# Shorten both ends of the run: initial node loads split over two DMA queues, and the last panel's PSUM result handled by two engines

A Trainium2 kernel in raw Bass, reviewed for correctness before it was run.

## The reference

~~~python
import numpy as np
import jax
import jax.numpy as jnp
def _softmax(x, axis=-1):
    return jax.nn.softmax(x, axis=axis)
def _gelu(x):
    return jax.nn.gelu(x, approximate=True)
def _silu(x):
    return jax.nn.silu(x)
def _sigmoid(x):
    return jax.nn.sigmoid(x)
def _layernorm(x, axis=-1, eps=1e-5):
    m = jnp.mean(x, axis=axis, keepdims=True)
    v = jnp.var(x, axis=axis, keepdims=True)
    return (x - m) / jnp.sqrt(v + eps)
def _scatter_add(tgt, idx, src, axis=0):
    return tgt.at[idx].add(src)
def _segment_sum(src, seg, n):
    return jax.ops.segment_sum(src, seg, n)
kernel_name = 'mk_adj_resnorm_d2_adj_128_c4228a'
def setup_inputs(seed: int = 0):
    np.random.seed(seed)
    _w = jnp.asarray
    def _rec_inputs():
        import jax
        import jax.numpy as jnp
        _gk = jax.random.key(seed)
        x = -0.000929 + 1 * jax.random.normal(jax.random.fold_in(_gk, 1), (8192, 128), jnp.float32)
        _w = (1.0 + jnp.arange(8192, dtype=jnp.float32)) ** -0.5
        _w = _w / _w.mean()
        _pij = jnp.clip(0.000976562 * _w[:, None] * _w[None, :], 0.0, 1.0)
        _a = jax.random.uniform(jax.random.fold_in(_gk, 2), (8192, 8192)) < _pij
        _a = jnp.logical_or(_a, jnp.eye(8192, dtype=bool))
        _af = _a.astype(jnp.float32)
        _af = _af * jax.random.uniform(jax.random.fold_in(_gk, 3), (8192, 8192), jnp.float32, 0.05, 1)
        adj = _af
        return x, adj
    x, adj = _rec_inputs()
    def _L0_gnn_setup():
        import jax, jax.numpy as jnp
        import numpy as np
        N = 8192
        H = 128
        key = jax.random.key(seed)
        k_x, k_A, k_W = jax.random.split(key, 3)
        x = jax.random.normal(k_x, (N, H), dtype=jnp.float32)
        A = jax.random.uniform(k_A, (N, N), dtype=jnp.float32)
        alpha = jnp.array([0.5], dtype=jnp.float32)
        bound = 1.0 / np.sqrt(H)
        W = jax.random.uniform(k_W, (H, H), dtype=jnp.float32, minval=-bound, maxval=bound)
        b = jnp.zeros((H,), dtype=jnp.float32)
        t = jnp.zeros((1,), dtype=jnp.float32)
        return {'t': t, 'x': x, 'A': A, 'alpha': alpha, 'W': W, 'b': b}
    _L0_gnn_all = _L0_gnn_setup()
    _L0_gnn_in = {k: v for k, v in _L0_gnn_all.items() if k in ('t', 'alpha', 'W', 'b', )}
    del _L0_gnn_all
    def _L1_gnn_setup():
        import jax, jax.numpy as jnp
        import numpy as np
        MIN_NORM = 1e-15
        PROJ_EPS = 1e-05
        C = 1.0
        def artanh(x):
            x = jnp.clip(x, -1.0 + 1e-07, 1.0 - 1e-07)
            return 0.5 * (jnp.log1p(x) - jnp.log1p(-x))
        def logmap0(p, c):
            sqrt_c = c ** 0.5
            norm = jnp.maximum(jnp.linalg.norm(p, axis=-1, keepdims=True), MIN_NORM)
            return p * (artanh(sqrt_c * norm) / (sqrt_c * norm))
        def expmap0(u, c):
            sqrt_c = c ** 0.5
            norm = jnp.maximum(jnp.linalg.norm(u, axis=-1, keepdims=True), MIN_NORM)
            return jnp.tanh(sqrt_c * norm) * u / (sqrt_c * norm)
        def proj(x, c):
            norm = jnp.maximum(jnp.linalg.norm(x, axis=-1, keepdims=True), MIN_NORM)
            maxnorm = (1.0 - PROJ_EPS) / c ** 0.5
            return jnp.where(norm > maxnorm, x / norm * maxnorm, x)
        def dense_att(x, adj, w, b):
            d = x.shape[-1]
            s_left = x @ w[:d]
            s_right = x @ w[d:]
            score = jax.nn.sigmoid(s_left[:, None] + s_right[None, :] + b[0])
            return adj * score
        key = jax.random.key(seed)
        k1, k2, k3, k4 = jax.random.split(key, 4)
        n, d = (8192, 128)
        x = jax.random.normal(k1, (n, d), jnp.float32) * 0.01
        adj = (jax.random.uniform(k2, (n, n), jnp.float32) < 0.005).astype(jnp.float32)
        std = 1.0 / np.sqrt(2 * d)
        w_par = jax.random.normal(k3, (2 * d,), jnp.float32) * std
        w_chi = jax.random.normal(k4, (2 * d,), jnp.float32) * std
        b_par = jnp.zeros((1,), jnp.float32)
        b_chi = jnp.zeros((1,), jnp.float32)
        return {'x': x, 'adj': adj, 'w_par': w_par, 'b_par': b_par, 'w_chi': w_chi, 'b_chi': b_chi}
    _L1_gnn_all = _L1_gnn_setup()
    _L1_gnn_in = {k: v for k, v in _L1_gnn_all.items() if k in ('w_par', 'b_par', 'w_chi', 'b_chi', )}
    del _L1_gnn_all
    return {
        "x": x,
        "adj": adj,
        "L0_gnn_t": _L0_gnn_in["t"],
        "L0_gnn_alpha": _L0_gnn_in["alpha"],
        "L0_gnn_W": _L0_gnn_in["W"],
        "L0_gnn_b": _L0_gnn_in["b"],
        "L1_gnn_w_par": _L1_gnn_in["w_par"],
        "L1_gnn_b_par": _L1_gnn_in["b_par"],
        "L1_gnn_w_chi": _L1_gnn_in["w_chi"],
        "L1_gnn_b_chi": _L1_gnn_in["b_chi"],
    }
def reference(x, adj, L0_gnn_t, L0_gnn_alpha, L0_gnn_W, L0_gnn_b, L1_gnn_w_par, L1_gnn_b_par, L1_gnn_w_chi, L1_gnn_b_chi):
    import jax
    import jax.numpy as jnp
    def _L0_gnn_ref(t, x, A, alpha, W, b):
        import jax, jax.numpy as jnp
        import numpy as np
        N = 8192
        H = 128
        a = alpha[0]
        A_prime = a * A
        diag = jnp.diagonal(A_prime) + (1.0 - a)
        A_prime = A_prime.at[jnp.arange(N), jnp.arange(N)].set(diag)
        out_degree = A_prime.sum(axis=1)
        inv_deg = jnp.where(out_degree == 0.0, 0.0, 1.0 / out_degree)
        x = inv_deg[:, None] * A_prime @ x
        x = x @ W.T + b
        return jax.nn.relu(x)
    def _L1_gnn_ref(x, adj, w_par, b_par, w_chi, b_chi):
        import jax, jax.numpy as jnp
        import numpy as np
        MIN_NORM = 1e-15
        PROJ_EPS = 1e-05
        C = 1.0
        def artanh(x):
            x = jnp.clip(x, -1.0 + 1e-07, 1.0 - 1e-07)
            return 0.5 * (jnp.log1p(x) - jnp.log1p(-x))
        def logmap0(p, c):
            sqrt_c = c ** 0.5
            norm = jnp.maximum(jnp.linalg.norm(p, axis=-1, keepdims=True), MIN_NORM)
            return p * (artanh(sqrt_c * norm) / (sqrt_c * norm))
        def expmap0(u, c):
            sqrt_c = c ** 0.5
            norm = jnp.maximum(jnp.linalg.norm(u, axis=-1, keepdims=True), MIN_NORM)
            return jnp.tanh(sqrt_c * norm) * u / (sqrt_c * norm)
        def proj(x, c):
            norm = jnp.maximum(jnp.linalg.norm(x, axis=-1, keepdims=True), MIN_NORM)
            maxnorm = (1.0 - PROJ_EPS) / c ** 0.5
            return jnp.where(norm > maxnorm, x / norm * maxnorm, x)
        def dense_att(x, adj, w, b):
            d = x.shape[-1]
            s_left = x @ w[:d]
            s_right = x @ w[d:]
            score = jax.nn.sigmoid(s_left[:, None] + s_right[None, :] + b[0])
            return adj * score
        x_tangent = logmap0(x, C)
        adj_att_par = dense_att(x_tangent, adj, w_par, b_par)
        adj_att_chi = dense_att(x_tangent, adj.T, w_chi, b_chi)
        support_t = adj_att_chi @ x_tangent + adj_att_par @ x_tangent
        return proj(expmap0(support_t, C), C)
    x = _layernorm(x + _L0_gnn_ref(L0_gnn_t, x, adj, L0_gnn_alpha, L0_gnn_W, L0_gnn_b), axis=-1)
    x = _layernorm(x + _L1_gnn_ref(x, adj, L1_gnn_w_par, L1_gnn_b_par, L1_gnn_w_chi, L1_gnn_b_chi), axis=-1)
    return x
_drawn_inputs = setup_inputs
def setup_inputs(seed=0):
    import zlib
    import numpy as np
    out = dict(_drawn_inputs(seed))
    spreads = {'L0_gnn_b': (0.0, 0.1)}
    factors = {'L1_gnn_w_par': 3.801, 'L1_gnn_w_chi': 4.306}
    for name, (base, spread) in spreads.items():
        noise = np.random.default_rng([zlib.crc32(name.encode()), seed]).standard_normal(out[name].shape)
        drawn = base * np.exp(spread * noise) if base else spread * noise
        out[name] = jnp.asarray(drawn.astype(out[name].dtype))
    for name, factor in factors.items():
        out[name] = (out[name] * factor).astype(out[name].dtype)
    return out
~~~

## The kernel before

This version passed the check below.

Parts that the change does not touch are left out, as marked.

~~~python
from contextlib import ExitStack
import concourse.bass as bass
from concourse import mybir
F32 = mybir.dt.float32
ALU = mybir.AluOpType
ACT = mybir.ActivationFunctionType
N = 8192
P = 128
D = 128
BP = 1024
NPAN = N // BP
TPP = BP // P
BANK = 512
GC = 512
GT = GC // P
NG = N // GC
TURNED = 0
LN_EPS = 1e-5
MIN_NORM = 1e-15
CLIP = 1.0 - 1e-7
MAXNORM = 1.0 - 1e-5
CH = 2 * BP
UPP = N // P
PPP = UPP // 2
PAIRS = NPAN * PPP
EARLY = 3
RING = 7
EXTRA = 3
CB = 3
KB = 3
SB = 3
PE_LAG = 2
(T_EVAC, T_FOLD, T_DEG, T_INV, T_LIN, T_RES, T_STATS, T_STD, T_TURN, T_XTT, T_LOGA, T_PRP, T_LN, T_FAC, T_XT, T_PRCR, T_ROWS,
 T_COPY, T_LOADL) = (0, 0, 1, 2, 4, 6, 7, 8, 8, 9, 9, 10, 10, 11, 12, 12, 14, 15, 17)
T_LOADX, T_SCALEX = 25, 29
T_UNITS = 14
T_OWN = 19
LATE_PE = {2: T_DEG, 6: T_LIN, 11: T_TURN, 16: T_PRP, 21: T_ROWS}
LATE_ACT = {14: T_STD, 17: T_XTT, 19: T_LN, 23: T_XT, 27: T_COPY}
LATE_DVE = {5: T_INV, 10: T_RES, 11: T_STATS, 15: T_LOGA, 20: T_FAC, 21: T_PRCR}
# ... lines 41 to 75 left out
UNIT_AT, UNIT, N_EARLY, GROUPS, ENDS = plan()
UNITS = len(UNIT)
GROUP_START = {0: 0} | {ENDS[k - 1] + 1: k for k in range(1, len(ENDS))}
LATE0 = N_EARLY
TURN = 4
BLOCK = [n for n in range(N_EARLY, UNITS) if UNIT[n][1] >= EARLY and UNIT[n][2] // TPP == UNIT[n][1]]
OWN = [n for i, n in enumerate(BLOCK) if i % TPP < TURN]
OWN_AT = {n: i for i, n in enumerate(OWN)}
BLOCK_AT = {n: i // TPP for i, n in enumerate(BLOCK)}
# ... lines 85 to 98 left out
FINALS = finals()
FIN_OF = {p: k for k, (p, _) in enumerate(FINALS)}
F_EVAC, F_SQUARE, F_NORMS, F_NORMS_SLOT, F_ROOT, F_FLOOR, F_INV, F_RSTD, F_SHIFT, F_TANH, F_MAPPED, F_INV2, F_SCALES, \
    F_NORM, F_TURN, F_SLOT, F_ADD, F_STATS, F_AGGR = 3, 4, 4, 6, 7, 8, 9, 9, 11, 12, 13, 14, 16, 14, 16, 18, 19, 20, 28
F_EPS = 30
F_STORE = 36
L_ROOT, L_RSTD, L_SHIFT, L_NORM = 34, 36, 37, 40
F_STEPS = 9
def f_steps(k, i):
    return k * F_STEPS + i
SLOT_TWO, SLOT_THREE = LATE0, LATE0 + 29
def slot_plan():
# ... lines 111 to 114 left out
    uses = []
    for n in range(UNITS):
        if n in starts:
            uses.append(starts[n] + (n,))
        uses.append(("unit", n, n))
    uses += [("norms", len(FINALS) - 1, UNITS), ("final", len(FINALS) - 1, UNITS)]
    last = 2
    for kind, i, n in uses:
# ... lines 123 to 132 left out
SLOT_OF_UNIT, SLOT_OF_NORMS, SLOT_OF_FINAL = slot_plan()
ROWS_GONE = max(k for k, (p, _, a) in enumerate(GROUPS) if p == 2 and a < NPAN - 1)
def load_plan():
# ... lines 136 to 140 left out
    late = len(kinds)
    for c in range((N_EARLY + 1) // 2, UNITS // 2):
        if 2 * c not in BLOCK_AT:
            kinds += [("nat", c), ("trn", c)]
# ... lines 145 to 159 left out
LOADS = load_plan()
LOAD_OF = {(kind, j): (e, c) for kind, j, e, _, c in LOADS}
# ... lines 162 to 177 left out
ROWS_OF = row_plan()
# ... lines 179 to 195 left out
EVAC_AT_PAIR, EVAC_AT_UNIT = evac_plan()
ADDED = [sum(p < EARLY and p < a < NPAN - 1 for p, _, a in GROUPS[:k]) for k in range(len(GROUPS))]
ADDED_ALL = ADDED[-1]
ROW_LOAD_AT = {}
# ... lines 200 to 202 left out
MORE = LATE0 + 16
# ... lines 204 to 208 left out
APART = {n for n in range(MORE + 8, UNITS) if n % 8 == 2 and n not in OWN_AT}
SUMS = [n + 1 - sum(m in APART for m in range(n + 1)) for n in range(UNITS)]
LAST_OF_EARLY = {ENDS[k]: k for k, (p, _, a) in enumerate(GROUPS) if p < EARLY and a == NPAN - 1}
GROUP_OF_FINAL = [max(k for k, (q, _, _) in enumerate(GROUPS) if q == p) for p, _ in FINALS]
def adj_resnorm_kernel(nc, x_g, xT, g_blk, a_blk, WT, b_row, alpha, w_par, b_par, w_chi, b_chi, out):
    with ExitStack() as ctx:
        def sb(name, shape):
            return ctx.enter_context(nc.sbuf_tensor(name, shape, F32))
        def sem(name):
            return ctx.enter_context(nc.semaphore(name))
        ring = sb("ring", [P, RING * CH])
        xA = sb("xA", [P, N])
        xtA = sb("xtA", [P, N])
        acc = sb("acc", [P, EARLY * BP])
# ... lines 223 to 253 left out
        s_n, s_nm, s_th, s_rn, s_s1, s_n2, s_s, s_sd, s_rs, s_mb, s_fac, s_e = [fs[:, k, :] for k in range(12)]
        uT = dsum[:, 0:BP]
        sqT = dsum[:, BP:2 * BP]
        x1f = [yb, res]
        def entry(e):
            if e == RING + EXTRA:
                return scores[:, 2, :, :].rearrange("p k c -> p (k c)")
            return ring[:, e * CH:(e + 1) * CH] if e < RING else xA[:, (e - RING) * CH:(e - RING + 1) * CH]
        def chi(n):
            b, _ = buffer_of(n, CB)
            return chi_few[:, b, :] if b < CB else xA[:, EXTRA * CH:EXTRA * CH + BP]
        def keys(n):
            return keys_few[:, n % KB, :]
        own_par = [taken[:, :], xA[:, EXTRA * CH + BP:EXTRA * CH + 2 * BP]]
        def natural_of_own(n, k):
            return loaded("nat", (BLOCK[BLOCK_AT[n] * TPP] + k) // 2), k % 2
# ... lines 270 to 277 left out
        ps = [ctx.enter_context(nc.psum_tensor(f"ps{k}", [P, CH], F32)) for k in range(2)]
        slots = [ps[0][:, 0:BP], ps[0][:, BP:CH], ps[1][:, 0:BP]]
        Y, E = slots[0], slots[1]
        outp = ps[1][:, BP:CH]
        plcl_d = nc.dram_tensor("plcl_d", [2, N], F32)
        const_in = sem("const_in")
        ident_ready = sem("ident_ready")
        oma_ready = sem("oma_ready")
        bpc2_ready = sem("bpc2_ready")
        x_first = sem("x_first")
        x_in = [sem(f"x_in{G}") for G in range(NG)]
        r_in = [sem(f"r_in{e}") for e in range(RING + EXTRA + 1)]
        l_in = [sem(f"l_in{k}") for k in range(3)]
# ... lines 291 to 300 left out
        h_ready = sem("h_ready")
        res_ready = sem("res_ready")
        var_ready = sem("var_ready")
        std_ready = sem("std_ready")
        w4_ready = sem("w4_ready")
        w4_centred = sem("w4_centred")
        u_ready = sem("u_ready")
        ln_ready = sem("ln_ready")
        fac_ready = sem("fac_ready")
        xt_ready = sem("xt_ready")
        xTp_ready = sem("xTp_ready")
        xTt_ready = sem("xTt_ready")
        prp_ready = sem("prp_ready")
        scored_ready = sem("scored_ready")
        prcr_ready = sem("prcr_ready")
        rowp_ready = sem("rowp_ready")
        rows_ready = sem("rows_ready")
        rows_out = sem("rows_out")
        c_ready = sem("c_ready")
        p_ready = sem("p_ready")
        own_turned = sem("own_turned")
        m1_ready = sem("m1_ready")
        m2_ready = sem("m2_ready")
        k_ready = sem("k_ready")
        kt_used = sem("kt_used")
        out_evac = sem("out_evac")
        acc_added = sem("acc_added")
        uT_ready = sem("uT_ready")
        norms_ready = sem("norms_ready")
        sq_ready = sem("sq_ready")
        f_norm = sem("f_norm")
        f_tanh = sem("f_tanh")
        f_step = sem("f_step")
        f_dev = sem("f_dev")
        e_ready = sem("e_ready")
        ve_ready = sem("ve_ready")
        v_ready = sem("v_ready")
        st_ready = sem("st_ready")
        fvar_ready = sem("fvar_ready")
        rs_ready = sem("rs_ready")
        mb_raw = sem("mb_raw")
        bias_ready = sem("bias_ready")
        o_ready = sem("o_ready")
        o_half = sem("o_half")
        out_done = sem("out_done")
        N_CONST = 9
        def slot_free(eng, before):
            kind, i = before
            if kind == "unit" and i in APART:
                eng.wait_ge(m1_ready, i + 1)
            elif kind == "unit":
                eng.wait_ge(k_ready, SUMS[i])
            elif kind == "norms":
                eng.wait_ge(f_norm, i + 1)
            elif kind == "final":
                eng.wait_ge(v_ready, i + 1)
            elif kind == "layer 0":
                eng.wait_ge(y_evac, 2 * NPAN)
            else:
                eng.wait_ge(rows_ready, NPAN)
                eng.wait_ge(prcr_ready, NPAN)
        block = ctx.enter_context(nc.Block())
        @block.sync
        def _(sp):
            def wait_free(e, before):
                if before is None:
                    if e == RING + EXTRA:
                        sp.wait_ge(c_ready, ENDS[ROWS_GONE] + 1)
                        sp.wait_ge(p_ready, ENDS[ROWS_GONE] + 1)
                    elif e >= RING:
                        sp.wait_ge(l0_used, PAIRS)
                    return
                kind, j = before
                if kind == "pair":
                    sp.wait_ge(l0_used, j + 1)
                    sp.wait_ge(deg_added, j + 1)
                elif kind == "trn":
                    sp.wait_ge(m1_ready, 2 * j + 2)
                else:
                    sp.wait_ge(m2_ready, 2 * j + 2)
                    if 2 * j in BLOCK_AT:
                        sp.wait_ge(own_turned, (BLOCK_AT[2 * j] + 1) * TURN)
            def store(k):
                p, _ = FINALS[k]
                sp.wait_ge(o_ready, k + 1)
                sp.dma_start(out[p * BP:(p + 1) * BP, :].rearrange("(c p t) d -> p c (t d)", p=P, t=2),
                             x1f[k % 2][:, :].rearrange("p (c e) -> p c e", e=2 * D)).then_inc(out_done, 16)
            for kind, j, e, before, _ in LOADS:
                if kind == "pair":
                    r, q = divmod(j, PPP)
                    src = g_blk[q // 4, r, (q % 4) * 2 * P:(q % 4 + 1) * 2 * P, :]
                else:
                    n = 2 * j
                    _, p, jt = UNIT[n]
                    at = jt % TPP * P
                    src = (g_blk if kind == "trn" else a_blk)[jt // TPP, p, at:at + 2 * P, :]
                    if kind == "nat":
                        for k, (_, b) in enumerate(FINALS):
                            if n == b + F_STORE and k > 0:
                                store(k - 1)
                if kind == "pair" and j in (2, 4):
                    sp.wait_ge(x_in[j // 2 - 1], 32 if j == 2 else 64)
                wait_free(e, before)
                sp.dma_start(entry(e), src.rearrange("(p t) c -> p (t c)", t=2)).then_inc(r_in[e], 16)
            store(NPAN - 2)
            half_panel = TPP // 2 * P
            for h, there, count in ((0, o_ready, NPAN), (1, o_half, 1)):
                at = (NPAN - 1) * BP + h * half_panel
                sp.wait_ge(there, count)
                sp.dma_start(out[at:at + half_panel, :].rearrange("(c p t) d -> p c (t d)", p=P, t=2),
                             x1f[(NPAN - 1) % 2][:, h * half_panel:(h + 1) * half_panel]
                             .rearrange("p (c e) -> p c e", e=2 * D)).then_inc(out_done, 16)
            sp.wait_ge(out_done, 16 * (NPAN + 1))
        @block.gpsimd
        def _(pool):
            pool.memset(ones[:, :], 1.0).then_inc(ident_ready, 1)
            pool.memset(epsc[:, :], LN_EPS).then_inc(ident_ready, 1)
            pool.memset(mean_of[:, :], 1.0 / D).then_inc(w4_ready, 1)
            pool.memset(ident[:, :], 0.0).then_inc(ident_ready, 1)
            pool.wait_ge(ident_ready, 3)
            pool.affine_select(out=ident[:, :], in_=ident[:, :], compare_op=ALU.not_equal, fill=1.0, base=0,
                               pattern=[[-1, P]], channel_multiplier=1).then_inc(ident_ready, 1)
            def fold(r):
                pool.wait_ge(deg_added, (r + 1) * PPP)
                pool.tensor_tensor(out=dsum[:, 0:BP], in0=dsum[:, 0:BP], in1=dsum[:, BP:2 * BP],
                                   op=ALU.add).then_inc(folded, 1)
            def second_product(n):
                t, here, count = loaded("nat", n // 2)
                pool.wait_ge(here, count)
                pool.wait_ge(c_ready, n + 1)
                pool.tensor_tensor(out=chi(n), in0=chi(n), in1=half(t, n),
                                   op=ALU.mult).then_inc(m2_ready, 1)
            def add_taken(k):
                p, _, a = GROUPS[k]
                if a == p:
                    return
                at = acc[:, p * BP:(p + 1) * BP]
                pool.wait_ge(out_evac, k + 1)
                pool.tensor_tensor(out=at, in0=taken[:, :], in1=at, op=ALU.add).then_inc(acc_added, 1)
            def norm_floor(k):
                at = slice(k * TPP, (k + 1) * TPP)
                pool.wait_ge(f_norm, k + 1)
                pool.tensor_scalar(s_nm[:, at], s_n[:, at], MIN_NORM, None, ALU.max).then_inc(f_step, 1)
            def mapped_norm(k):
                at = slice(k * TPP, (k + 1) * TPP)
                pool.wait_ge(f_step, f_steps(k, 2))
                pool.wait_ge(f_tanh, k + 1)
                pool.tensor_tensor(out=s_s1[:, at], in0=s_th[:, at], in1=s_rn[:, at], op=ALU.mult).then_inc(f_step, 1)
                pool.wait_ge(f_step, f_steps(k, 3))
# ... lines 450 to 492 left out
            for g in range(PAIRS):
# ... lines 494 to 498 left out
                if g in EVAC_AT_PAIR:
                    add_taken(EVAC_AT_PAIR[g])
            for n in range(N_EARLY, UNITS):
                if n == LATE0 + 2 * T_FOLD:
                    fold(NPAN - 1)
# ... lines 504 to 516 left out
        def _(act):
# ... lines 518 to 576 left out
            def sigmoids(n):
# ... lines 578 to 582 left out
                if before in APART:
                    act.wait_ge(kt_used, before + 1)
                elif before is not None:
                    act.wait_ge(k_ready, SUMS[before])
# ... lines 587 to 613 left out
            def take_out(k):
                p, _, a = GROUPS[k]
                act.wait_ge(kt_used, ENDS[k] + 1)
                if a == p:
                    act.activation(acc[:, p * BP:(p + 1) * BP], outp, ACT.Copy).then_inc(out_evac, 1)
                else:
                    act.wait_ge(acc_added, ADDED[k])
                    act.activation(taken[:, :], outp, ACT.Copy).then_inc(out_evac, 1)
            def evacuate(k):
                _, b = FINALS[k]
                act.wait_ge(kt_used, b)
                act.wait_ge(uT_ready, k)
                act.activation(uT, outp, ACT.Copy).then_inc(out_evac, 1)
            def evacuate_early_panel(k):
                p, _, _ = GROUPS[k]
                act.wait_ge(kt_used, ENDS[k] + 1)
                act.activation(acc[:, p * BP:(p + 1) * BP], outp, ACT.Copy).then_inc(out_evac, 1)
            def square(k):
                p, _ = FINALS[k]
                act.wait_ge(out_evac, GROUP_OF_FINAL[k] + 1)
                act.wait_ge(norms_ready, k)
                act.activation(sqT, uT if p >= EARLY else acc[:, p * BP:(p + 1) * BP], ACT.Square).then_inc(sq_ready, 1)
            def norm(k):
                at = slice(k * TPP, (k + 1) * TPP)
                act.wait_ge(norms_ready, k + 1)
                act.activation(s_n[:, at], slots[SLOT_OF_NORMS[k][0]][:, 0:TPP], ACT.Sqrt).then_inc(f_norm, 1)
            def final_deviation(k):
                at = slice(k * TPP, (k + 1) * TPP)
                act.wait_ge(ve_ready, k + 1)
                act.activation(s_sd[:, at], s_e[:, at], ACT.Sqrt).then_inc(f_dev, 1)
            def tanh(k):
                at = slice(k * TPP, (k + 1) * TPP)
                act.wait_ge(f_step, f_steps(k, 1))
                act.activation(s_th[:, at], s_nm[:, at], ACT.Tanh).then_inc(f_tanh, 1)
            def final_normalise(k, i):
                if i == 0:
                    act.wait_ge(bias_ready, k + 1)
                t = x1f[k % 2][:, i * D:(i + 1) * D]
                j = k * TPP + i
                ins = act.activation(t, t, ACT.Identity, bias=s_mb[:, j:j + 1], scale=s_rs[:, j:j + 1])
                if i == (TPP - 1 if k < NPAN - 1 else TPP // 2 - 1):
                    ins.then_inc(o_ready, 1)
            def final(k, step):
                if step == F_EVAC and FINALS[k][0] >= EARLY:
                    evacuate(k)
                if step == F_SQUARE:
                    square(k)
                if step == F_ROOT:
                    norm(k)
                    if k > 0:
                        final_deviation(k - 1)
                if step == F_TANH:
                    tanh(k)
                if k > 0 and F_NORM <= step < F_NORM + TPP:
                    final_normalise(k - 1, step - F_NORM)
                if k == NPAN - 2:
                    if step == L_ROOT:
                        final_deviation(k)
                    if L_NORM <= step < L_NORM + TPP:
                        final_normalise(k, step - L_NORM)
            def load_nodes(G):
                src = x_g[G].rearrange("(a t) (c s d) -> s a c t d", t=2, s=2, d=D)
                for c in range(2):
                    for h in range(2):
                        at = G * GC + c * 2 * D
                        act.dma_start(xA[h * P // 2:(h + 1) * P // 2, at:at + 2 * D]
                                      .rearrange("a (t d) -> a t d", t=2), src[h, :, c]).then_inc(x_first if G == c == 0 else x_in[G], 16)
            load_nodes(0)
            load_nodes(1)
            for dst, src in (
                (alph[:, :], alpha.rearrange("(a d) -> a d", a=1).to_broadcast([P, 1])),
                (WTs[:, :], WT), (bb[:, :], b_row.rearrange("(a d) -> a d", a=1).to_broadcast([P, D])),
                (bpc[:, 0:1], b_par.rearrange("(a d) -> a d", a=1).to_broadcast([P, 1])),
                (bpc[:, 1:2], b_chi.rearrange("(a d) -> a d", a=1).to_broadcast([P, 1])),
                (w4[:, 0:1], w_par[0:D].rearrange("(d a) -> d a", a=1)),
                (w4[:, 1:2], w_chi[0:D].rearrange("(d a) -> d a", a=1)),
                (w4[:, 2:3], w_par[D:2 * D].rearrange("(d a) -> d a", a=1)),
                (w4[:, 3:4], w_chi[D:2 * D].rearrange("(d a) -> d a", a=1)),
            ):
                act.dma_start(dst, src).then_inc(const_in, 16)
            act.wait_ge(ident_ready, 4)
            for G in range(2, NG):
                load_nodes(G)
            load_xT(0)
            scale_xT(0)
            for g in range(PAIRS):
                r, q = divmod(g, PPP)
                if r > 0:
                    passage(r - 1, q)
                if g in EVAC_AT_PAIR:
                    take_out(EVAC_AT_PAIR[g])
                if g in UNIT_AT:
                    for k in ROW_LOAD_AT.get(UNIT_AT[g], ()):
                        next_rows(k)
                    sigmoids(UNIT_AT[g])
            for n in range(N_EARLY, UNITS):
                passage(NPAN - 1, LATE_ACT.get(n - LATE0))
                for k, (_, b) in enumerate(FINALS):
                    if n >= b:
                        final(k, n - b)
                for k in ROW_LOAD_AT.get(n, ()):
                    next_rows(k)
                if n in EVAC_AT_UNIT:
                    take_out(EVAC_AT_UNIT[n])
                if n - F_EVAC - 1 in LAST_OF_EARLY:
                    evacuate_early_panel(LAST_OF_EARLY[n - F_EVAC - 1])
                sigmoids(n)
            k = NPAN - 1
            act.preload_act_table(ACT.Sqrt)
            evacuate(k)
            square(k)
            norm(k)
            tanh(k)
            act.preload_act_table(ACT.Sqrt)
            final_deviation(k)
            for i in range(TPP // 2):
                final_normalise(k, i)
        @block.vector
        def _(dve):
            steps = [0]
            def step(ins):
                steps[0] += 1
                ins.then_inc(dve_step, 1)
                dve.wait_ge(dve_step, steps[0])
            def degree_sums(g):
                r, q = divmod(g, PPP)
                t, here, count = loaded("pair", g)
                dve.wait_ge(here, count)
                if q < 2:
                    if q == 0:
                        dve.wait_ge(folded, r)
                    else:
                        dve.wait_ge(deg_ready, r)
                    dve.tensor_tensor(out=half(dsum, 1 - q), in0=half(t, 0), in1=half(t, 1), op=ALU.add) \
                        .then_inc(deg_added, 1)
                    return
                dve.wait_ge(deg_added, g)
                dve.tensor_tensor(out=dsum[:, :], in0=dsum[:, :], in1=t, op=ALU.add).then_inc(deg_added, 1)
            def evacuate_y(r):
                dve.wait_ge(y_first, r + 1)
                dve.wait_ge(xTs_scaled, r + 1)
                for h in range(BP // BANK):
                    if h == 1:
                        dve.wait_ge(l0_used, (r + 1) * PPP)
                    at = slice(h * BANK, (h + 1) * BANK)
                    dve.scalar_tensor_tensor(out=yb[:, at], in0=Y[:, at], scalar=alph[:, 0:1], in1=yb[:, at],
                                             op0=ALU.mult, op1=ALU.add).then_inc(y_evac, 1)
            def inverse_degrees(r):
                dve.wait_ge(deg_ready, r + 1)
                step(dve.tensor_scalar(dg, E[:, 0:TPP], alph[:, 0:1], oma[:, 0:1], ALU.mult, ALU.add))
                step(dve.scalar_tensor_tensor(out=sf, in0=dg, scalar=0.0, in1=dg, op0=ALU.is_equal, op1=ALU.add))
                step(dve.reciprocal(rc, sf))
                dve.scalar_tensor_tensor(out=inv, in0=dg, scalar=0.0, in1=rc, op0=ALU.not_equal, op1=ALU.mult) \
                    .then_inc(inv_ready, 1)
            def residual(r):
                dve.wait_ge(h_ready, r + 1)
                dve.wait_ge(inv_ready, r + 1)
                dve.wait_ge(xt_ready, r)
                dve.wait_ge(xTp_ready, r)
                for k in range(TPP):
                    ins = dve.scalar_tensor_tensor(out=res[:, k * D:(k + 1) * D], in0=E[:, k * D:(k + 1) * D],
                                                   scalar=inv[:, k:k + 1], in1=bb[:, :], op0=ALU.mult, op1=ALU.add)
                step(ins)
                dve.scalar_tensor_tensor(out=res[:, :], in0=res[:, :], scalar=0.0, in1=xA[:, r * BP:(r + 1) * BP],
                                         op0=ALU.max, op1=ALU.add).then_inc(res_ready, 1)
            def statistics(r):
                dve.wait_ge(res_ready, r + 1)
                for k in range(TPP):
                    ins = dve.bn_stats(bst[:, k, :], res[:, k * D:(k + 1) * D])
                step(ins)
                for k in range(TPP):
                    ins = dve.bn_aggr(mv[:, k, :], bst[:, k, :])
# ... lines 786 to 835 left out
            def first_product(n):
# ... lines 837 to 845 left out
                if n in APART:
                    dve.wait_ge(kt_used, n - KB + 1)
                dve.tensor_tensor(out=keys(n) if n in APART else s, in0=s, in1=other, op=ALU.mult).then_inc(m1_ready, 1)
            def key(n):
# ... lines 850 to 853 left out
                if n >= KB:
                    dve.wait_ge(kt_used, n - KB + 1)
                dve.tensor_tensor(out=keys(n), in0=slots[SLOT_OF_UNIT[n][0]], in1=chi(n),
                                  op=ALU.add).then_inc(k_ready, 1)
# ... lines 858 to 864 left out
            def add_residual(k):
                dve.wait_ge(f_step, f_steps(k, F_STEPS))
                dve.wait_ge(uT_ready, k + 1)
                if k >= 2:
                    dve.wait_ge(out_done, 16 * (k - 1))
# ... lines 870 to 883 left out
                    dve.wait_ge(fvar_ready, k)
                ins = dve.bn_stats(bstf[:, i, :], x1f[k % 2][:, i * D:(i + 1) * D])
                if i == TPP - 1:
                    ins.then_inc(st_ready, 1)
            def variances(k):
                dve.wait_ge(st_ready, k + 1)
                for i in range(TPP):
                    ins = dve.bn_aggr(mvf[:, k * TPP + i, :], bstf[:, i, :])
                ins.then_inc(fvar_ready, 1)
            def final_inverse(k):
                at = slice(k * TPP, (k + 1) * TPP)
                dve.wait_ge(f_dev, k + 1)
                dve.reciprocal(s_rs[:, at], s_sd[:, at]).then_inc(rs_ready, 1)
            def final(k, i):
                if i == F_INV:
                    norm_inverse(k, 1)
                if i == F_INV2:
                    norm_inverse(k, 5)
                if k > 0 and i == F_RSTD:
                    final_inverse(k - 1)
                if i == F_ADD:
                    add_residual(k)
                if F_STATS <= i < F_STATS + TPP:
                    final_statistics(k, i - F_STATS)
                if i == F_AGGR:
                    variances(k)
                if k == NPAN - 2:
                    if i == L_RSTD:
                        final_inverse(k)
            def constants():
                dve.wait_ge(const_in, 16 * N_CONST)
                dve.tensor_scalar(oma[:, :], alph[:, :], -1.0, 1.0, ALU.mult, ALU.add).then_inc(oma_ready, 1)
                dve.wait_ge(oma_ready, 1)
                for k in range(TPP):
                    dve.tensor_copy(bpc2[:, 2 * k:2 * k + 2], bpc[:, :]).then_inc(bpc2_ready, 1)
                dve.wait_ge(bpc2_ready, TPP)
                dve.wait_ge(w4_ready, 2)
                dve.tensor_tensor(out=w4[:, :], in0=w4[:, :], in1=E[:, 0:4], op=ALU.subtract).then_inc(w4_centred, 1)
            for g in range(PAIRS):
                r, q = divmod(g, PPP)
                if r > 0 and q == T_EVAC:
                    evacuate_y(r - 1)
                if g - 1 in UNIT_AT:
                    key(UNIT_AT[g - 1])
                if g == 8:
                    constants()
                degree_sums(g)
                if r > 0:
                    passage(r - 1, q)
                if g in UNIT_AT:
                    first_product(UNIT_AT[g])
            evacuate_y(NPAN - 1)
            for n in range(N_EARLY, UNITS):
                passage(NPAN - 1, LATE_DVE.get(n - LATE0))
                for k, (_, b) in enumerate(FINALS):
                    final(k, n - b)
                if n == N_EARLY and PAIRS - 1 in UNIT_AT:
                    key(n - 1)
                first_product(n)
                key(n)
            k = NPAN - 1
            norm_inverse(k, 1)
            norm_inverse(k, 5)
            add_residual(k)
            for i in range(TPP):
                final_statistics(k, i)
            variances(k)
            final_inverse(k)
            dve.wait_ge(bias_ready, k + 1)
            for i in range(TPP // 2, TPP):
                t, j = x1f[k % 2][:, i * D:(i + 1) * D], k * TPP + i
                ins = dve.tensor_scalar(t, t, s_rs[:, j:j + 1], s_mb[:, j:j + 1], ALU.mult, ALU.add)
            ins.then_inc(o_half, 1)
        @block.tensor
        def _(pe):
            def pair(g):
                r, q = divmod(g, PPP)
                t, here, count = loaded("pair", g)
                pe.wait_ge(here, count)
                if g == 0:
                    pe.wait_ge(x_first, 32)
                elif g == 1:
                    pe.wait_ge(x_in[0], 32)
                elif r == 0:
                    pe.wait_ge(x_in[q // 2], 64)
                order = [(h, tt) for tt in range(2) for h in range(BP // BANK)]
                for h, tt in sorted(order) if q in (0, PPP - 1) else order:
                    tile = 2 * q + tt
                    if r > 0 and q == 0 and tt == 0:
                        pe.wait_ge(y_evac, 2 * r - 1 + h)
                    ins = pe.matmul(Y[:, h * BANK:(h + 1) * BANK], xA[:, tile * D:(tile + 1) * D],
                                    t[:, tt * BP + h * BANK:tt * BP + (h + 1) * BANK],
                                    start=(tile == 0), stop=(tile == UPP - 1))
                    if q == PPP - 1 and (h, tt) == (0, 1):
                        ins.then_inc(y_first, 1)
                ins.then_inc(l0_used, 1)
            def degrees(r):
                pe.wait_ge(folded, r + 1)
                pe.wait_ge(rows_ready, r)
                for k in range(TPP):
                    ins = pe.matmul(E[:, k:k + 1], columns(dsum, k), ones[:, 0:1], start=True, stop=True)
                ins.then_inc(deg_ready, 1)
            def linear(r):
                pe.wait_ge(y_evac, 2 * (r + 1))
                pe.wait_ge(inv_ready, r + 1)
                for k in range(TPP):
                    ins = pe.matmul(E[:, k * D:(k + 1) * D], columns(yb, k), WTs[:, :], start=True, stop=True)
                ins.then_inc(h_ready, 1)
            def turn_residual(r):
                pe.wait_ge(res_ready, r + 1)
                for k in range(TPP):
                    ins = pe.transpose(E[:, k * P:(k + 1) * P], res[:, k * D:(k + 1) * D], ident[:, :])
                ins.then_inc(xTp_ready, 1)
            def column_scores(r):
                pe.wait_ge(xTt_ready, r + 1)
                for k in range(TPP):
                    ins = pe.matmul(E[:, 4 * k:4 * k + 4], xTt[:, k * P:(k + 1) * P], w4[:, :], start=True, stop=True)
                ins.then_inc(prp_ready, 1)
            def row_scores(r):
                pe.wait_ge(scored_ready, r + 1)
                pe.wait_ge(prcr_ready, r + 1)
                for t in range(2):
                    ins = pe.transpose(E[0:TPP, t * P:(t + 1) * P], scored[:, t:2 * TPP:2], ident[:, :])
# ... lines 1007 to 1018 left out
            def products(n):
                k, p, jt = UNIT[n]
                begins = is_first(n)
                if begins:
                    pe.wait_ge(out_evac, k)
                if begins and p < EARLY and GROUPS[k][2] == NPAN - 1:
                    begins = False
                    pe.wait_ge(acc_added, ADDED_ALL)
                    for h in range(BP // BANK):
                        at = p * BP + h * BANK
                        pe.matmul(outp[:, h * BANK:(h + 1) * BANK], ident[:, :], acc[:, at:at + BANK],
                                  start=True, stop=False)
                pe.wait_ge(xt_ready, jt // TPP + 1)
# ... lines 1032 to 1035 left out
                for h in range(BP // BANK):
                    ins = pe.matmul(outp[:, h * BANK:(h + 1) * BANK], xtA[:, jt * D:(jt + 1) * D],
                                    keys(n)[:, h * BANK:(h + 1) * BANK], start=begins,
                                    stop=is_end(n) and n not in APART)
                if n in APART:
                    pe.wait_ge(m2_ready, n + 1)
                    for h in range(BP // BANK):
                        ins = pe.matmul(outp[:, h * BANK:(h + 1) * BANK], xtA[:, jt * D:(jt + 1) * D],
                                        chi(n)[:, h * BANK:(h + 1) * BANK], start=False, stop=is_end(n))
                ins.then_inc(kt_used, 1)
            def turn_own(n):
                s, before = SLOT_OF_UNIT[n]
# ... lines 1048 to 1053 left out
            def norms(k):
                pe.wait_ge(sq_ready, k + 1)
                s, before = SLOT_OF_NORMS[k]
                slot_free(pe, before)
                for j in range(TPP):
                    ins = pe.matmul(slots[s][:, j:j + 1], columns(sqT, j), ones[:, 0:1], start=True, stop=True)
                ins.then_inc(norms_ready, 1)
            def turn(k):
                p, b = FINALS[k]
                pe.wait_ge(out_evac, GROUP_OF_FINAL[k] + 1)
                s, before = SLOT_OF_FINAL[k]
                slot_free(pe, before)
                src = uT if p >= EARLY else acc[:, p * BP:(p + 1) * BP]
                for j in range(TPP):
                    ins = pe.transpose(slots[s][:, j * D:(j + 1) * D], columns(src, j), ident[:, :])
                ins.then_inc(uT_ready, 1)
            for g in range(PAIRS):
                r, q = divmod(g, PPP)
# ... lines 1072 to 1083 left out
            for g in range(PAIRS - PE_LAG, PAIRS):
                if g in UNIT_AT:
                    products(UNIT_AT[g])
            for n in range(N_EARLY, UNITS):
                passage(NPAN - 1, LATE_PE.get(n - LATE0))
                for k, (_, b) in enumerate(FINALS):
# ... lines 1090 to 1098 left out
def kernel(x, adj, L0_gnn_t, L0_gnn_alpha, L0_gnn_W, L0_gnn_b, L1_gnn_w_par, L1_gnn_b_par, L1_gnn_w_chi, L1_gnn_b_chi):
# ... lines 1100 to 1103 left out
    arrays = {
        "x_g": x.reshape(NG, GT, P, D).transpose(0, 2, 1, 3).reshape(NG, P, GC),
        "xT": x.T,
        "g_blk": adj.T.reshape(NPAN, BP, NPAN, BP).transpose(0, 2, 1, 3),
# ... lines 1108 to 1116 left out
    args = [nc.dram_tensor(k, v.shape, mybir.dt.from_np(v.dtype), kind="ExternalInput").ap() for k, v in arrays.items()]
    out = nc.dram_tensor("out_0", (N, D), F32, kind="ExternalOutput").ap()
# ... lines 1119 to 1122 left out
~~~

## The change

The first node tile pair moves to the sync queue. At the tail, the last output panel is no longer copied to SBUF and then squared in series on one engine. ScalarE squares the accumulator `outp` straight from PSUM into `sqT`, while VectorE copies the same accumulator into `uT` for the later transpose. The norms can then start about one panel copy earlier.

~~~diff
--- before.py
+++ after.py
@@ -358,8 +358,14 @@
                 eng.wait_ge(y_evac, 2 * NPAN)
             else:
                 eng.wait_ge(rows_ready, NPAN)
                 eng.wait_ge(prcr_ready, NPAN)
+        def load_pair_nodes(queue, G, c):
+            src = x_g[G].rearrange("(a t) (c s d) -> s a c t d", t=2, s=2, d=D)
+            for h in range(2):
+                at = G * GC + c * 2 * D
+                queue.dma_start(xA[h * P // 2:(h + 1) * P // 2, at:at + 2 * D].rearrange("a (t d) -> a t d", t=2),
+                                src[h, :, c]).then_inc(x_first if G == c == 0 else x_in[G], 16)
         block = ctx.enter_context(nc.Block())
         @block.sync
         def _(sp):
             def wait_free(e, before):
@@ -384,8 +390,9 @@
                 p, _ = FINALS[k]
                 sp.wait_ge(o_ready, k + 1)
                 sp.dma_start(out[p * BP:(p + 1) * BP, :].rearrange("(c p t) d -> p c (t d)", p=P, t=2),
                              x1f[k % 2][:, :].rearrange("p (c e) -> p c e", e=2 * D)).then_inc(out_done, 16)
+            load_pair_nodes(sp, 0, 0)
             for kind, j, e, before, _ in LOADS:
                 if kind == "pair":
                     r, q = divmod(j, PPP)
                     src = g_blk[q // 4, r, (q % 4) * 2 * P:(q % 4 + 1) * 2 * P, :]
@@ -671,14 +678,11 @@
                         final_deviation(k)
                     if L_NORM <= step < L_NORM + TPP:
                         final_normalise(k, step - L_NORM)
             def load_nodes(G):
-                src = x_g[G].rearrange("(a t) (c s d) -> s a c t d", t=2, s=2, d=D)
                 for c in range(2):
-                    for h in range(2):
-                        at = G * GC + c * 2 * D
-                        act.dma_start(xA[h * P // 2:(h + 1) * P // 2, at:at + 2 * D]
-                                      .rearrange("a (t d) -> a t d", t=2), src[h, :, c]).then_inc(x_first if G == c == 0 else x_in[G], 16)
+                    if G > 0 or c > 0:
+                        load_pair_nodes(act, G, c)
             load_nodes(0)
             load_nodes(1)
             for dst, src in (
                 (alph[:, :], alpha.rearrange("(a d) -> a d", a=1).to_broadcast([P, 1])),
@@ -719,10 +723,11 @@
                     evacuate_early_panel(LAST_OF_EARLY[n - F_EVAC - 1])
                 sigmoids(n)
             k = NPAN - 1
             act.preload_act_table(ACT.Sqrt)
-            evacuate(k)
-            square(k)
+            act.wait_ge(kt_used, UNITS)
+            act.wait_ge(norms_ready, k)
+            act.activation(sqT, outp, ACT.Square).then_inc(sq_ready, 1)
             norm(k)
             tanh(k)
             act.preload_act_table(ACT.Sqrt)
             final_deviation(k)
@@ -941,8 +946,11 @@
                     key(n - 1)
                 first_product(n)
                 key(n)
             k = NPAN - 1
+            dve.wait_ge(kt_used, UNITS)
+            dve.wait_ge(uT_ready, k)
+            dve.tensor_copy(uT, outp).then_inc(out_evac, 1)
             norm_inverse(k, 1)
             norm_inverse(k, 5)
             add_residual(k)
             for i in range(TPP):
~~~

## The check

The check is the build for the chip, then a run in the instruction-level simulator with its race detector on. The run must end, and the outputs must be finite and agree with the reference within bounds. The ways it can end:

A. it passes
B. a data race: two accesses to the same memory (SBUF, PSUM or DRAM) that nothing orders, a PSUM bank conflict among them
C. a semaphore race: a wait that different increments can meet, or an increment or clear that is not ordered with a wait and can change what the wait sees
D. deadlock or hang: instructions wait on each other for ever, whether the build finds the cycle, the simulator stops, or the run times out
E. NaN or inf turns up in an output or on the way
F. wrong values: finite, but they differ from the reference by more than the check allows
G. a read of memory that was never written or still holds another tile's data, or an access out of bounds
H. the build refuses the kernel: no space, an operand or instruction that the hardware rules do not allow, or a check of the builder such as low-precision accumulation
I. the chip stops the program with an error

## The review, before the run

**Least trusted: two readers of `outp` at the tail.** `outp = ps[1][:, BP:CH]` is 1024 fp32 columns, which is two whole 2 KiB banks on all 128 partitions.

- ScalarE now runs `act.activation(sqT, outp, ACT.Square)` after `act.wait_ge(kt_used, UNITS)` and `act.wait_ge(norms_ready, k)`.
- VectorE runs `dve.tensor_copy(uT, outp)` after `dve.wait_ge(kt_used, UNITS)` and `dve.wait_ge(uT_ready, k)`.
- `norms_ready >= 7` and `uT_ready >= 7` come from the previous final panel. PE issues that work before the last products, so both are normally old by then.
- Both engines are therefore released by the same last `kt_used` increment and walk the same two banks in the same order.
- Neither waits on the other. ScalarE signals `sq_ready`, which only PE's `norms` consumes. VectorE signals `out_evac`, whose full count only PE's `turn` consumes.
- The old code had one reader: `evacuate` copied to `uT`, and `square` then read SBUF.

The bytes are only read, so an ordinary read/write race rule finds nothing. The Trainium skill's "PSUM — Partial Sum Buffer" page, however, counts a ScalarE read beside a VectorE read of one bank and quadrant as a collision. It reports wrong data for the readers. Nothing here staggers the banks or adds a semaphore between the two reads. Elsewhere the shown code keeps engines on separate banks: `evacuate_y` reads the first bank after `y_first` while PE finishes the second. The open question is whether the detector applies the bank rule to two reads.

**`out_evac` now has two incrementing engines.** PE waits `out_evac >= k` before group k begins. When `kt_used` reaches UNITS, every earlier ScalarE increment has already been observed, so VectorE's increment can only be the last one. Pool's `add_taken` waits concern earlier groups. `turn(7)` needs the full count. Safe.

**`uT` reuse across engines.** VectorE overwrites a buffer ScalarE used to own.
- `square(6)` reads `uT` and increments `sq_ready`.
- PE's `norms(6)` waits for that and precedes `turn(6)`, since `F_NORMS` is 4 and `F_TURN` is 16.
- `turn(6)` raises `uT_ready` to 7, which VectorE waits for.

PE's and ScalarE's earlier reads are therefore both ordered before the copy. Safe.

**`sqT` reuse.** `norms_ready >= 7` covers PE's reads in `norms(6)`. `uT` and `sqT` are disjoint halves of `dsum`. Dropping ScalarE's `uT_ready` wait is harmless, because ScalarE no longer writes `uT`.

**Progress.** `norms(7)` needs ScalarE's square and `turn(7)` needs VectorE's copy. Neither producer waits on that PE work. VectorE issues the copy before `norm_inverse(k, 1)`, so it does not sit behind the step chain. No cycle found.

**Node loads.**
- Sync issues two DMAs for G=0, c=0, so `x_first` reaches 32, which is what `pair(0)` waits for.
- ScalarE issues two for G=0, c=1, so `x_in[0]` reaches 32, as `pair(1)` and sync's wait at j=2 require.
- Each later group still gets four DMAs, so its semaphore reaches 64.
- The guard `if G > 0 or c > 0` neither skips nor repeats a transfer.
- Sync issues its pair before the ring loads and before any wait, so it cannot block itself.
- Slices and the rearrange are unchanged.
- The later overwrite of `xA` as ring entries still follows `l0_used >= PAIRS`, and PE observed `x_first` before that.

**Legality and numerics.** ScalarE and VectorE may both read fp32 PSUM, and the old Copy already spanned both banks in one instruction. Squaring PSUM fp32 gives the same input values as squaring an fp32 copy. PE has written all of `outp` by `kt_used = UNITS`, so there is no uninitialised read.

Every byte dependency closes. The unordered pair of reads on one PSUM bank does not.

A 0.41, B 0.51, C 0.02, D 0.02, E 0.01, F 0.01, G 0.01, H 0.005, I 0.005

Forecast: B

## The result

The version failed with a data race.

~~~text
PsumBankConflict: PSUM bank conflict (core 0): DVE READ(ps1) and the earlier Activation READ(ps1) both use PSUM bank 6, partitions 0-31, and nothing orders them: the earlier instruction is Activation instruction #1363 and engine DVE is only synchronized with Activation instructions through #1362. Two engines may not access one 2048-byte PSUM bank within the same 32-partition quadrant at the same time, reads included and whether or not their bytes overlap (here partitions 0-127 on Activation and 0-127 on DVE): the bank is one single-ported RAM per partition and the hardware does not arbitrate. On trn2 the NEFF runs to completion and NRT reports TRAINIUM_NC_ERROR_TYPE_PSUM_COLLISION (NRT_EXEC_COMPLETED_WITH_ERR, code 1004), a colliding read can return corrupted data and a colliding Activation or DVE write is mostly dropped; measured for every pairing of a PE write, an Activation read or write and a DVE read or write in one block, clean across quadrants and across banks. Order the two with a semaphore wait, or put them on different banks. (neuron-cc's scheduler fences such pairs, in a pass concourse does not run; Tile serializes the accesses to each PSUM bank.)
Prior Instruction I-7273 : ACT Activation wait:S[norms_ready]>=7 out=[dt.float32@dsum_set+1024:[[2048, 128], [1, 1024]]] in=[dt.float32@ps1_set+1024:[[2048, 128], [1, 1024]], 0, 1, 0] func=ActivationFunctionType.Square  update:S[sq_ready]++1
Current Instruction I-12521 : DVE TensorCopy wait:S[uT_ready]>=7 out=[dt.float32@dsum_set:[[2048, 128], [1, 1024]]] in=[dt.float32@ps1_set+1024:[[2048, 128], [1, 1024]]]  update:S[out_evac]++1
~~~

## The repair

A later version passed the same check. Against the failing version:

~~~diff
--- before.py
+++ after.py
@@ -337,18 +337,20 @@
         v_ready = sem("v_ready")
         st_ready = sem("st_ready")
         fvar_ready = sem("fvar_ready")
         rs_ready = sem("rs_ready")
         mb_raw = sem("mb_raw")
         bias_ready = sem("bias_ready")
         o_ready = sem("o_ready")
         o_half = sem("o_half")
         out_done = sem("out_done")
+        end_copied = sem("end_copied")
+        end_squared = sem("end_squared")
         N_CONST = 9
         def slot_free(eng, before):
             kind, i = before
             if kind == "unit" and i in APART:
                 eng.wait_ge(m1_ready, i + 1)
             elif kind == "unit":
                 eng.wait_ge(k_ready, SUMS[i])
             elif kind == "norms":
                 eng.wait_ge(f_norm, i + 1)
@@ -720,19 +722,21 @@
                 if n in EVAC_AT_UNIT:
                     take_out(EVAC_AT_UNIT[n])
                 if n - F_EVAC - 1 in LAST_OF_EARLY:
                     evacuate_early_panel(LAST_OF_EARLY[n - F_EVAC - 1])
                 sigmoids(n)
             k = NPAN - 1
             act.preload_act_table(ACT.Sqrt)
             act.wait_ge(kt_used, UNITS)
             act.wait_ge(norms_ready, k)
-            act.activation(sqT, outp, ACT.Square).then_inc(sq_ready, 1)
+            act.activation(sqT[:, BANK:BP], outp[:, BANK:BP], ACT.Square).then_inc(end_squared, 1)
+            act.wait_ge(end_copied, 1)
+            act.activation(sqT[:, 0:BANK], outp[:, 0:BANK], ACT.Square).then_inc(sq_ready, 1)
             norm(k)
             tanh(k)
             act.preload_act_table(ACT.Sqrt)
             final_deviation(k)
             for i in range(TPP // 2):
                 final_normalise(k, i)
         @block.vector
         def _(dve):
             steps = [0]
@@ -943,19 +947,21 @@
                 for k, (_, b) in enumerate(FINALS):
                     final(k, n - b)
                 if n == N_EARLY and PAIRS - 1 in UNIT_AT:
                     key(n - 1)
                 first_product(n)
                 key(n)
             k = NPAN - 1
             dve.wait_ge(kt_used, UNITS)
             dve.wait_ge(uT_ready, k)
-            dve.tensor_copy(uT, outp).then_inc(out_evac, 1)
+            dve.tensor_copy(uT[:, 0:BANK], outp[:, 0:BANK]).then_inc(end_copied, 1)
+            dve.wait_ge(end_squared, 1)
+            dve.tensor_copy(uT[:, BANK:BP], outp[:, BANK:BP]).then_inc(out_evac, 1)
             norm_inverse(k, 1)
             norm_inverse(k, 5)
             add_residual(k)
             for i in range(TPP):
                 final_statistics(k, i)
             variances(k)
             final_inverse(k)
             dve.wait_ge(bias_ready, k + 1)
             for i in range(TPP // 2, TPP):
~~~

## Which parts matter

Each of these was run through the same check:

- only the part of the repair at lines 346 to 346 (from `N_CONST = 9`) of the failing version: failed with a data race, as before
- the repair without its part at lines 729 to 729 (from `act.activation(sqT, outp, ACT.Square).then_inc(sq_ready, 1)`) of the failing version: failed with a data race, as before
- the repair without its part at lines 952 to 952 (from `dve.tensor_copy(uT, outp).then_inc(out_evac, 1)`) of the failing version: failed with a data race, as before

## Why

**The two reads.** `outp = ps[1][:, BP:CH]` is 1024 fp32 columns, 4096 bytes per partition, so it fills two 2048-byte banks. `ps` holds two tensors of `CH` = 2048 columns, four banks each. The second tensor's upper half is therefore banks 6 and 7, which matches "PSUM bank 6" and `ps1_set+1024` in the message.

Before the change, only ScalarE read `outp` at the tail. `evacuate(k)` copied it to `uT`, and `square(k)` then read `uT` in SBUF. The change gave `outp` two readers on two engines:

- ScalarE: `act.activation(sqT, outp, ACT.Square).then_inc(sq_ready, 1)`
- VectorE: `dve.tensor_copy(uT, outp).then_inc(out_evac, 1)`

**Why nothing orders them.** ScalarE waits for `kt_used` at `UNITS` and `norms_ready` at 7. VectorE waits for `kt_used` at `UNITS` and `uT_ready` at 7. PE increments all three semaphores, for work that comes before either read.

The square announces itself only through `sq_ready`, whose shown waiter is PE's `norms`. The copy announces itself only through `out_evac`, whose only shown waiter this late in the run is PE's `turn`. Neither reader waits for the other.

So when VectorE issues the copy, the last ScalarE instruction it is known to follow is the one before the square: "only synchronized with Activation instructions through #1362", with the square as #1363. Both reads cover partitions 0-127 of bank 6. The detector applies the bank rule to reads too, and reports `PsumBankConflict`. "Earlier" in the message marks which read the simulator met first; it is not an ordering the program guarantees.

**What the repair does.** It splits both reads at `BANK` and exchanges the halves:

- ScalarE squares `outp[:, BANK:BP]` (bank 7) and raises `end_squared`. It waits for `end_copied`, then squares `outp[:, 0:BANK]` (bank 6).
- VectorE copies `outp[:, 0:BANK]` (bank 6) and raises `end_copied`. It waits for `end_squared`, then copies `outp[:, BANK:BP]` (bank 7).

The first reads are on different banks, and each second read follows the other engine's read of that bank. Each engine raises its semaphore before it waits, so the exchange cannot block itself. `sq_ready` and `out_evac` move to the second halves, so PE is still released only after the whole panel. This is a cure: it adds real order on each bank and still lets the engines work side by side.

**What the runs decide.** The two declarations alone, at the `N_CONST = 9` part, failed as before, because nothing uses the semaphores. The repair without the ScalarE part failed as before, and so did the repair without the VectorE part. This repair needs both engine parts, and they need the declarations for their names.

The node-load split between the sync and ScalarE queues is the same in the failing and the passing version, so it has no part in the fault.

**Not settled.** The report names only bank 6. Bank 7 had the same unordered pair of reads in the code, but no report for it is shown. No run shows how long the reads would overlap. Having one engine wait until the other had read all of `outp` should also remove the conflict, at the price of the overlap (not run).

## On a chip

Harm is likely on a chip: the Trainium skill's "PSUM — Partial Sum Buffer" page reports a measured collision error (status 1004) for a ScalarE read overlapping a VectorE read of one bank and quadrant, with mostly wrong data for the readers. In this code the same last `kt_used` increment releases both reads, so overlap is probable, and corrupted `sqT` or `uT` would spoil the last output panel. This kernel was not run on a chip, so the overlap itself is an inference.

## The review in hindsight

The review was right in letter and place. The deciding step was to list what each tail read waits for and who consumes its signal: "Neither waits on the other. ScalarE signals `sq_ready`, which only PE's `norms` consumes." That, with both reads covering the same two whole banks, leads to the unordered pair that the tool reported.

One weakness lies in the weighting. It kept 0.41 on a pass because of "The open question is whether the detector applies the bank rule to two reads." The page it cited lists ScalarE-read against VectorE-read among the measured collisions, as the review itself said, so the hardware rule was not in doubt. Only the checker's coverage was unknown, and the message settles it with "reads included and whether or not their bytes overlap".

Its clearance of the node loads agrees with the repaired version, which keeps that split and passes.

## What to carry to other kernels

When a change lets a second engine read a PSUM tile directly, treat the two reads as a conflict unless a semaphore orders them on each 2048-byte bank and 32-partition quadrant that both touch. A wait that both readers share on the producer orders each after the producer, but not against the other. To keep both engines busy, start them on different banks and exchange the banks through a pair of semaphores, each raised by the completion of its engine's first read and placed before that engine's wait. Do not leave the signal to the consumer on the first half, and check that it covers the writes of both halves.
